# A change to a kernel

A Trainium2 kernel in raw Bass. Each change is traced through the code before it is run; then its result is given, and at the end why.

## The inputs

From the reference program:

~~~python
kernel_name = 'mk_seq_preln_d1_jaxref_r8_f59ed2'
_drawn_inputs = setup_inputs
def setup_inputs(seed: int=0):
    np.random.seed(seed)
    _w = jnp.asarray
    def _L0_attn_setup():
        import jax, jax.numpy as jnp
        import numpy as np
        NUM_HEADS = 16
        def _stablemax3_s(x):
            pos = 1.0 + x * (1.0 + 0.5 * x * (1.0 + x / 3.0))
            neg = 1.0 / (1.0 - x * (1.0 - 0.5 * x * (1.0 - x / 3.0)))
            return jnp.where(x >= 0, pos, neg)
        def stablemax3(logits, axis=-1):
            logits = logits - jnp.max(logits, axis=axis, keepdims=True)
            s = _stablemax3_s(logits)
            return s / jnp.sum(s, axis=axis, keepdims=True)
        key = jax.random.key(seed)
        k1, k2, k3 = jax.random.split(key, 3)
        B, S, D = (2, 256, 128)
        x = jax.random.normal(k1, (B, S, D), dtype=jnp.float32)
        w_qkv = jax.random.normal(k2, (3 * D, D), dtype=jnp.float32) * 0.02
        w_out = jax.random.normal(k3, (D, D), dtype=jnp.float32) * 0.02
        b_out = jnp.zeros((D,), dtype=jnp.float32)
        return {'x': x, 'w_qkv': w_qkv, 'w_out': w_out, 'b_out': b_out}
    _L0_attn_in = _L0_attn_setup()
    def _L0_ffn_setup():
        import jax, jax.numpy as jnp
        import numpy as np
        B, S, D, F, E, K = (4, 256, 128, 512, 4, 2)
        key = jax.random.key(seed)
        k = jax.random.split(key, 6)
        x = jax.random.normal(k[0], (B, S, D), jnp.float32)
        router_w = jax.random.normal(k[1], (D, E), jnp.float32) * D ** (-0.5)
        router_b = jnp.zeros((E,), jnp.float32)
        w1 = jax.random.normal(k[2], (E, D, F), jnp.float32) * 0.02
        w3 = jax.random.normal(k[3], (E, D, F), jnp.float32) * 0.02
        w2 = jax.random.normal(k[4], (E, F, D), jnp.float32) * 0.02
        return {'x': x, 'router_w': router_w, 'router_b': router_b, 'w1': w1, 'w3': w3, 'w2': w2}
    _L0_ffn_in = _L0_ffn_setup()
    _d = {'L0_attn_x': _L0_attn_in['x'], 'L0_attn_w_qkv': _L0_attn_in['w_qkv'], 'L0_attn_w_out': _L0_attn_in['w_out'], 'L0_attn_b_out': _L0_attn_in['b_out'], 'L0_ffn_router_w': _L0_ffn_in['router_w'], 'L0_ffn_router_b': _L0_ffn_in['router_b'], 'L0_ffn_w1': _L0_ffn_in['w1'], 'L0_ffn_w3': _L0_ffn_in['w3'], 'L0_ffn_w2': _L0_ffn_in['w2']}
    _x0 = _d['L0_attn_x']
    _d['L0_attn_x'] = jax.random.normal(jax.random.fold_in(jax.random.key(seed), 1), (32, 256, 128), dtype=_x0.dtype)
    del _x0
    return _d
def setup_inputs(seed=0):
    import zlib
    import numpy as np
    out = dict(_drawn_inputs(seed))
    spreads = {'L0_attn_b_out': (0.0, 0.1), 'L0_ffn_router_b': (0.0, 0.8)}
    factors = {'L0_attn_w_qkv': 8.0,
     'L0_attn_w_out': 8.0,
     'L0_ffn_router_w': 8.0,
     'L0_ffn_w1': 6.373,
     'L0_ffn_w3': 6.343,
     'L0_ffn_w2': 6.352}
    for name, (base, spread) in spreads.items():
        noise = np.random.default_rng([zlib.crc32(name.encode()), seed]).standard_normal(out[name].shape)
        drawn = base * np.exp(spread * noise) if base else spread * noise
        out[name] = jnp.asarray(drawn.astype(out[name].dtype))
    for name, factor in factors.items():
        out[name] = (out[name] * factor).astype(out[name].dtype)
    return out
~~~

## The kernel

This version passes the check below. Parts that the changes do not touch are left out, as marked.

~~~python
import concourse.bass as bass
from concourse import mybir
from contextlib import ExitStack
def attention_then_experts_kernel(nc: bass.Bass, x: bass.AP, w_qkv: bass.AP, w_out: bass.AP, b_out: bass.AP,
                                  router_w: bass.AP, router_b: bass.AP, w1: bass.AP, w3: bass.AP, w2: bass.AP,
                                  out: bass.AP):
    F32 = mybir.dt.float32
    F32R = mybir.dt.float32r
    ALU = mybir.AluOpType
    ACT = mybir.ActivationFunctionType
    AX = mybir.AxisListType
    B, S, D = x.shape
    E, _, F = w1.shape
# ... lines 14 to 34 left out
    with ctx:
# ... lines 36 to 41 left out
        w1_hi = sb("w1_hi", [128, E, F], F32R)
        w1_lo = sb("w1_lo", [128, E, F], F32R)
        w3_hi = sb("w3_hi", [128, E, F], F32R)
# ... lines 45 to 49 left out
        earlier = sb("earlier", [128, E, E])
# ... lines 51 to 112 left out
        misc = ctx.enter_context(nc.psum_tensor("misc", [128, 512], F32))
# ... lines 114 to 126 left out
        ld_w1 = sem("ld_w1")
        ld_w3 = sem("ld_w3")
# ... lines 129 to 148 left out
        xnT_full = sem("xnT_full")
        xnT_ok = sem("xnT_ok")
# ... lines 151 to 160 left out
        stacked = [sem(f"stacked{i}") for i in range(2)]
        s_full = sem("s_full")
        s_used = sem("s_used")
# ... lines 164 to 209 left out
        STACKED = 16 * 12
# ... lines 211 to 214 left out
        def has(i, off):
            return not isinstance(i, int) or 0 <= no(i, off) < B
# ... lines 217 to 219 left out
        def settled(n):
            return not isinstance(n, int) or n >= 2
# ... lines 222 to 267 left out
        def _(sp):
# ... lines 269 to 285 left out
            def first_half(i, off):
# ... lines 287 to 289 left out
                split, scratch_read, w_used = value(n + 2), value(pair_count(i, off, STACKED)), value(U * n)
# ... lines 291 to 296 left out
                if has(i, off + 1):
                    after(sp, qk_ok, split)
                    after(sp, stacked[1 - par], scratch_read)
# ... lines 300 to 313 left out
                if has(i, off + 1):
# ... lines 315 to 334 left out
                    for r, part in enumerate((1, 3, 1, 3)):
                        if isinstance(i, int) and n == -1:
                            continue
                        sp.dma_start(stack_rows(k_stack[par], r), stack_part(part)).then_inc(stacked[par], 16)
                    for r, part in enumerate((0, 0, 2, 2)):
                        for j in range(2):
                            sp.dma_start(pad_rows(q_pad[par], r, j), pad_part(part, j)).then_inc(stacked[par], 16)
# ... lines 342 to 378 left out
        def _(pool):
# ... lines 380 to 404 left out
            def first_half(i, off):
# ... lines 406 to 417 left out
                if isinstance(i, int) and no(i, off) == 0:
                    low_weights(0, w1_lo, w1_hi)
                if isinstance(i, int) and no(i, off) == 1:
                    low_weights(1, w3_lo, w3_hi)
# ... lines 422 to 435 left out
            def second_half(i, off):
# ... lines 437 to 473 left out
                if has(i, off - 1):
# ... lines 475 to 482 left out
                    if settled(no(i, off)) and has(i, off + 2):
# ... lines 484 to 548 left out
        def _(act):
            def first_half(i, off):
# ... lines 551 to 569 left out
                if isinstance(i, int) and n == -1:
# ... lines 571 to 579 left out
                    for r, part in enumerate((1, 3, 1, 3)):
                        nc.scalar.dma_start(stack_rows(k_stack[0], r), stack_part(part)).then_inc(stacked[0], 16)
# ... lines 582 to 595 left out
                    act.wait_ge(attnT_full, m + 1)
                    after(act, res_full, m)
                    nc.scalar.copy(attn_T[:], misc[:, 0:S]).then_inc(attnT_ok, 1)
                early = isinstance(i, int) and n == 1
                square(0)
                square(1)
                if settled(n):
                    if has(i, off + 1):
                        values_copied()
                    silu(1)
                    values_T_copied()
                    square(2)
                    silu(2)
                    square(3)
                    silu(3)
                    square(4)
                    silu(4)
                    square(5)
                    silu(5)
                    square(6)
                    attention_T_copied()
                    silu(6)
                    square(7)
                    silu(7)
                    return
                if early:
                    square(2)
                    square(3)
                    square(4)
                if has(i, off + 1):
                    values_copied()
                if has(i, off - 1):
                    values_T_copied()
                silu(1)
                if not early:
                    square(2)
                silu(2)
                if not early:
                    square(3)
                silu(3)
                if not early:
                    square(4)
                silu(4)
                square(5)
                if early:
                    square(6)
                if has(i, off - 1):
                    attention_T_copied()
                silu(5)
                if not early:
                    square(6)
                silu(6)
                square(7)
                silu(7)
            def second_half(i, off):
                n = no(i, off)
                if has(i, off - 2) or n == -2:
                    act.preload_act_table_set("natural_log_exp_and_others")
                def high_weights(k, hi):
                    nc.scalar.copy(hi[:].rearrange("p e f -> p (e f)"),
                                   hid[:, NB // 2 * k:NB // 2 * (k + 1), :].rearrange("p n t -> p (n t)")
                                   ).then_inc(w_hi_ok, 1)
                def log_of(g):
                    act.wait_ge(poly_ok, U * n + C * (g + 1))
                    nc.scalar.activation(poly[:, C * g:C * (g + 1), :], poly[:, C * g:C * (g + 1), :], ACT.Ln,
                                         bias=two[:]).then_inc(ln_ok, 1)
                def weights_of(g):
                    act.wait_ge(ln_ok, G * n + g + 1)
                    nc.scalar.activation(poly[:, C * g:C * (g + 1), :], poly[:, C * g:C * (g + 1), :], ACT.Exp,
                                         scale=-1.0).then_inc(p_ok, 1)
                if has(i, off):
                    log_of(0)
                if settled(n):
                    log_of(1)
                lo, hi = (0 if has(i, off - 1) else C), (2 * C if has(i, off + 2) else C)
                if lo < hi:
                    k = n + 2
                    s = slice(lo, hi)
                    act.wait_ge(agg_ok, k + 1)
                    nc.scalar.activation(ln_var[:, s], mean_var[:, s, 1], ACT.Ln, bias=eps_all[:, 0:1]).then_inc(lnv_ok, 1)
# ... lines 676 to 691 stand in the diff
                    weights_of(1)
                    log_of(3)
                    weights_of(2)
                    weights_of(3)
                for g in range(G):
                    if settled(n):
                        break
                    if has(i, off) and g < G - 1:
                        log_of(g + 1)
                    if has(i, off):
                        weights_of(g)
                if has(i, off - 1):
                    m = n - 1
# ... lines 705 to 713 stand in the diff
                    act.wait_ge(a_full, k + 1)
                    after(act, hid_ok, k - 1 if u > 1 else k - u)
                    nc.scalar.activation(silu_a[:, u % 2, :], late_set(m, u)[0], ACT.Silu).then_inc(silu_ok, 1)
                m, k, s = B - 1, B + 2, slice(0, C)
                act.preload_act_table_set("silu_and_others")
                act.wait_ge(pv_full, G * B)
                act.wait_ge(oq_full, B - 1)
                nc.scalar.copy(o_T[:], pv).then_inc(o_ok, 1)
                silu(LATE, 0)
                silu(LATE, 1)
                act.wait_ge(attnT_full, B)
                act.wait_ge(res_full, B - 1)
                nc.scalar.copy(attn_T[:], misc[:, 0:S]).then_inc(attnT_ok, 1)
                silu(LATE, 2)
                silu(LATE, 3)
                act.preload_act_table_set("natural_log_exp_and_others")
                act.wait_ge(var_ok, k + 1)
                nc.scalar.activation(ln_var[:, s], var_eps[:, s], ACT.Ln).then_inc(lnv_ok, 1)
                act.wait_ge(lnv_ok, k + 1)
                act.wait_ge(rstd_ok, k)
                nc.scalar.activation(rstd0[:, s], ln_var[:, s], ACT.Exp, scale=-0.5).then_inc(rstd0_ok, 1)
                act.preload_act_table_set("silu_and_others")
                for u in range(4, UP):
                    silu(LATE, u)
                for u in range(UP):
                    silu(m, u)
                act.preload_act_table_set("natural_log_exp_and_others")
                act.wait_ge(shift_ok, m + 1)
                act.wait_ge(gates_ok, GATE * m)
                nc.scalar.activation(exp_l[:], shifted[:], ACT.Exp).then_inc(exp_ok, 1)
            act.wait_ge(consts_v, 1)
            act.wait_ge(consts_ok, 3)
            over_batches(act, first_half, second_half)
            drain()
        @block.vector
        def _(dve):
            nc.vector.memset(two[:], 2.0).then_inc(consts_v, 1)
            def projections():
                dve.wait_ge(wT_full, 1)
                by_part = misc[:].rearrange("p (s d) -> p s d", s=4)
                for part, factor in ((0, 1.0), (1, -SCALE), (2, 1.0), (3, 1.0)):
                    nc.vector.tensor_scalar(proj_T[:, part, :], by_part[:, part, :], factor, None,
                                            ALU.mult).then_inc(proj_ok, 1)
            def blank_values(par):
                nc.vector.memset(v_pad[par][:], 0.0).then_inc(consts_v, 1)
                dve.wait_ge(consts_v, 2 + 2 * par)
                nc.vector.memset(v_pad[par][:, :, :, 16 + HD], 1.0).then_inc(consts_v, 1)
            def input_statistics(m):
                dve.wait_ge(x_loaded, 16 * (m + 1))
                for c in range(C):
                    nc.vector.bn_stats(stats[:, C + c, :], x_in[:, c, :])
            def attention_added(i, off):
                n = no(i, off)
                m, par = n - 1, (off - 1) % 2
                dve.wait_ge(res_full, m + 1)
                dve.wait_ge(xres_ok, m + 1)
                after(dve, stored[par], pair_count(i, off - 3, 16))
                for c in range(C):
                    nc.vector.tensor_tensor(y_acc[par][:, c, :], misc[:, c * D:(c + 1) * D],
                                            x_resb[:, c, :], ALU.add).then_inc(y_ok, 1)
            def first_half(i, off):
                n = no(i, off)
                def hidden(u):
                    k = UP * (n - 2) + u
                    dve.wait_ge(b_full, k + 1)
                    dve.wait_ge(silu_ok, k + 1)
                    if u == 0:
                        after(dve, down_full, n - 2)
                    nc.vector.tensor_tensor(hid[:, 2 * u:2 * u + 2, :].rearrange("p a t -> p (a t)"),
                                            silu_a[:, u % 2, :], b_bank[u], ALU.mult).then_inc(hid_ok, 1)
                def polynomial(u):
                    k = U * n + u
                    dve.wait_ge(sq_ok, k + 1)
                    if u % C == 0:
                        after(dve, pv_full, G * (n - 1) + u // C + 1)
                    nc.vector.scalar_tensor_tensor(poly[:, u, :], w_sq[:, u % 2, :], 3.0,
                                                   distance_buf(n, u),
                                                   ALU.add, ALU.mult).then_inc(poly_ok, 1)
                if isinstance(i, int) and n == -2:
                    input_statistics(0)
# ... lines 794 to 809 left out
                if settled(n):
# ... lines 811 to 837 left out
            def second_half(i, off):
# ... lines 839 to 936 left out
                if settled(n):
# ... lines 938 to 1130 left out
        def _(pe):
# ... lines 1132 to 1170 left out
            def up_a_unit(i, off, u):
# ... lines 1172 to 1175 left out
                up(u, up_a, w1_hi, w1_lo, a_full)
            def up_b_unit(i, off, u):
# ... lines 1178 to 1187 left out
                up(u, b_bank[u], w3_hi, w3_lo, b_full)
            def late_operand(m):
                return (xn2_hi[:], xn2_lo[:]) if m == LATE else (q_tile[:, 0, :], q_tile[:, 1, :])
            def late_up_a(m, u):
# ... lines 1192 to 1197 left out
                up(u, late_set(m, u)[0], w1_hi, w1_lo, a_full, late_operand(m))
            def late_up_b(m, u):
                if m > LATE or u > 2:
                    pe.wait_ge(hid_ok, late_used(m, u))
                up(u, late_set(m, u)[1], w3_hi, w3_lo, b_full, late_operand(m))
            def distances(i, off, u):
                m, par = no(i, off), off % 2
                if u == 0:
                    pe.wait_ge(s_used, U * (m + 1))
                    pe.wait_ge(stacked[par], pair_count(i, off, STACKED))
# ... lines 1208 to 1220 left out
            def first_half(i, off):
# ... lines 1222 to 1277 left out
                if settled(n):
# ... lines 1279 to 1343 left out
                if has(i, off - 2):
                    up_a_unit(i, off - 2, 6)
                output_projection()
                spares(2)
                distance(7)
                spares(10)
                if has(i, off - 2):
                    up_a_unit(i, off - 2, 7)
                    up_b_unit(i, off - 2, 6)
                    up_b_unit(i, off - 2, 7)
            def second_half(i, off):
                n = no(i, off)
                if isinstance(i, int) and n == 1:
                    pe.wait_ge(split_ok, 2)
                    pe.wait_ge(ld_bias, 16 * 3)
                def scores(g):
                    m, par = n + 1, (off + 1) % 2
                    if isinstance(i, int) and m == 0:
                        pe.wait_ge(first_tiled[min(g, 2)], TILED)
                    if g == 0:
                        after(pe, poly_ok, U * m)
                        after(pe, tiled, TILED * m)
                    else:
                        if g == 1 and has(i, off - 2):
                            pe.wait_ge(hid_ok, UP * (n - 1))
                        if g == 1 and has(i, off - 1):
                            pe.wait_ge(o_ok, n)
                        pe.wait_ge(s_used, U * m + 2 * g - 1)
                    for c in range(C):
                        for h in range(4):
                            rows, at = slice(TILE * h, TILE * (h + 1)), (C * (h % 2) + c) * S
                            op = nc.tensor.matmul(score_buf[2 * g + h // 2][:, at:at + S],
                                                  q_tile[rows, g, c * 128:(c + 1) * 128],
                                                  k_tile[rows, g, :], start=True, stop=True)
                            if c == C - 1 and h % 2:
                                op.then_inc(s_full, 1)
                def down(c, e):
                    if not has(i, off - 2):
                        return
                    m = n - 2
                    if c == 0 and e == 0:
                        if isinstance(i, int) and m == 0:
                            pe.wait_ge(ld_experts, 16)
                        pe.wait_ge(hid_ok, UP * (m + 1) - 1)
                    if c == 0:
                        pe.wait_ge(gated, UP * m + FB // 2 * (e + 1))
                    for f in range(FB):
                        last = nc.tensor.matmul(up_b[:, c * D:(c + 1) * D], hid[:, FB * e + f, c * 128:(c + 1) * 128],
                                                w2_sb[:, FB * e + f, :], start=(e == 0 and f == 0),
                                                stop=(e == E - 1 and f == FB - 1))
                    if e == E - 1 and c == C - 1:
                        last.then_inc(down_full, 1)
                def score(g):
                    if has(i, off + 1):
                        scores(g)
                def router_operand():
                    m = n - 1
                    pe.wait_ge(xn2_ok, m + 1)
                    pe.wait_ge(y_ok, C * (m + 1))
                    for c in range(C):
                        last = nc.tensor.transpose(misc[:, c * 128:(c + 1) * 128], xn2[:, c, :], ident[:])
                    last.then_inc(xn2T_full, 1)
                def queries_operand():
                    m = n + 2
                    pe.wait_ge(xn_ok, m + 1)
                    after(pe, v_ok, m)
                    if has(i, off - 1):
                        pe.wait_ge(xn2_out, n)
                    for c in range(C):
                        last = nc.tensor.transpose(misc[:, S + c * 128:S + (c + 1) * 128], xn[:, c, :], ident[:])
                    last.then_inc(xnT_full, 1)
                def router_logits():
                    m = n - 1
                    pe.wait_ge(xn2_out, m + 1)
                    after(pe, acc_ok, m)
                    for c in range(C):
                        cs = slice(c * 128, (c + 1) * 128)
                        last = nc.tensor.matmul(router_out[:, c, :], xn2_T[:, cs], rw[:], start=True, stop=True)
                    last.then_inc(lg_full, 1)
                def maxima_T():
# ... lines 1424 to 1430 stand in the diff
                                                   mx[:].rearrange("p h c -> p (h c)"), ident[:], start=True, stop=True)
                    last.then_inc(mT_full, 1)
                def queries_and_keys():
                    m = n + 2
                    pe.wait_ge(xnT_ok, m + 1)
                    if has(i, off + 1) and not (isinstance(i, int) and m == 1):
                        pe.wait_ge(m_ok, n + 2)
                    dst = qk_out_of(m)
                    if settled(n):
                        if isinstance(i, int) and n == 2:
                            pe.wait_ge(proj_split_ok, 2)
                        pe.wait_ge(xn_lo_ok, n - 1)
                        for s in range(2):
                            last = exact(dst[:, s * S:(s + 1) * S], (proj_hi[:, s, :], proj_lo[:, s, :]),
                                         (xn_split[:, 0, :], xn_split[:, 1, :]))
                        last.then_inc(qk_full, 1)
                        return
                    nc.tensor.matmul(dst[:, 0:S], proj_T[:, 0, :], xn_T[:], start=True, stop=True)
                    nc.tensor.matmul(dst[:, S:2 * S], proj_T[:, 1, :], xn_T[:], start=True,
                                     stop=True).then_inc(qk_full, 1)
                filling = isinstance(i, int) and -1 <= n <= 1
                if settled(n):
                    score(0)
                    down(0, 0)
                    down(0, 1)
                    score(1)
                    down(0, 2)
                    down(0, 3)
                    down(1, 0)
                    score(2)
                    down(1, 1)
                    down(1, 2)
                    router_operand()
                    score(3)
                    down(1, 3)
                    if has(i, off + 2):
                        queries_operand()
                    weighted_values(i, off, 0)
                    weighted_values(i, off, 1)
                    if has(i, off + 1):
                        maxima_T()
                    router_logits()
                    up_a_unit(i, off - 1, 0)
                    if has(i, off + 2):
                        queries_and_keys()
                    if isinstance(i, int) and n == B - 1:
                        up_b_unit(i, off - 1, 0)
                        late_up_a(LATE, 1)
                        late_up_b(LATE, 1)
                    weighted_values(i, off, 2)
                    if not (isinstance(i, int) and n == B - 1):
                        up_b_unit(i, off - 1, 0)
                    return
                if isinstance(i, int) and n == -1:
                    spare_products(up_b, 18)
                score(0)
                if filling:
                    spare_products(up_b, 4)
                down(0, 0)
                down(0, 1)
                down(0, 2)
                score(1)
                if filling:
                    spare_products(up_b, 4)
                down(0, 3)
                down(1, 0)
                score(2)
                if filling:
                    spare_products(up_b, 4)
                down(1, 1)
                if has(i, off - 1):
                    router_operand()
                down(1, 2)
                score(3)
                if isinstance(i, int) and n <= 0:
                    queries_operand()
# ... lines 1507 to 1512 stand in the diff
                    maxima_T()
                    spare_products(up_b, 3)
                    queries_and_keys()
                if has(i, off):
                    weighted_values(i, off, 0)
                if has(i, off) and not (isinstance(i, int) and n == 0):
# ... lines 1519 to 1525 stand in the diff
                if isinstance(i, int) and n == -1:
                    spare_products(up_a, 14)
                if has(i, off - 1):
                    up_a_unit(i, off - 1, 0)
                if has(i, off - 1):
                    up_b_unit(i, off - 1, 0)
                if has(i, off + 2) and not (isinstance(i, int) and -1 <= n <= 0):
                    queries_and_keys()
                if isinstance(i, int) and n == B - 1:
                    late_up_a(LATE, 1)
                    late_up_b(LATE, 1)
                if has(i, off) and not (isinstance(i, int) and n == 0):
                    weighted_values(i, off, 2)
            def drain():
                m = B - 1
                def ups(b, u):
                    late_up_a(b, u)
                    late_up_b(b, u)
                def down(b, e):
                    pe.wait_ge(hid_ok, UP * b + FB // 2 * (e + 1) + (1 if b == LATE and e == 0 else 0))
                    if b == LATE and e == E - 1:
                        pe.wait_ge(lg_ok, B)
                    if b > LATE and e == 0:
                        pe.wait_ge(summed, C * (E - 1))
                    if b > LATE and e == E - 1:
                        pe.wait_ge(acc_ok, B - 1)
                    for c in range(C):
                        for f in range(FB):
                            last = nc.tensor.matmul(late_expert(c, e), hid[:, FB * e + f, c * 128:(c + 1) * 128],
                                                    w2_sb[:, FB * e + f, :], start=(f == 0), stop=(f == FB - 1))
                    last.then_inc(late_down, 1)
                weighted_values(m // 2, m % 2, 3)
                late_up_a(LATE, 2)
                pe.wait_ge(o_ok, B)
                pe.wait_ge(xn2_out, m)
                for c in range(C):
                    for a in range(G // 2):
                        at = (c * G // 2 + a) * 128
                        last = nc.tensor.transpose(misc[:, at:at + 128], o_T[:, a, c * 128:(c + 1) * 128], ident[:])
                last.then_inc(oq_full, 1)
                late_up_b(LATE, 2)
                late_up_a(LATE, 3)
                pe.wait_ge(attn_ok, B)
                for c in range(C):
                    last = nc.tensor.transpose(misc[:, c * 128:(c + 1) * 128], attn[:, c, :], ident[:])
                last.then_inc(attnT_full, 1)
                late_up_b(LATE, 3)
                pe.wait_ge(attnT_ok, B)
                for c in range(C):
                    last = nc.tensor.matmul(misc[:, c * D:(c + 1) * D], attn_T[:, c * 128:(c + 1) * 128],
                                            proj_T[:, 3, :], start=True, stop=True)
                last.then_inc(res_full, 1)
                ups(LATE, 4)
                down(LATE, 0)
                ups(LATE, 5)
                pe.wait_ge(xn2_ok, B)
                pe.wait_ge(y_ok, C * B)
                for c in range(C):
                    last = nc.tensor.transpose(misc[:, c * 128:(c + 1) * 128], xn2[:, c, :], ident[:])
                last.then_inc(xn2T_full, 1)
                ups(LATE, 6)
                pe.wait_ge(xn2_out, B)
                for c in range(C):
                    last = nc.tensor.matmul(late_router[:, c, :], xn2_T[:, c * 128:(c + 1) * 128], rw[:],
                                            start=True, stop=True)
                last.then_inc(lg_full, 1)
                down(LATE, 1)
                ups(LATE, 7)
                down(LATE, 2)
                ups(m, 0)
                ups(m, 1)
                down(LATE, 3)
                for e in range(E - 1):
                    ups(m, 2 * e + 2)
                    ups(m, 2 * e + 3)
                    down(m, e)
                down(m, E - 1)
            over_batches(pe, first_half, second_half)
            drain()
_INS = ['L0_attn_x', 'L0_attn_w_qkv', 'L0_attn_w_out', 'L0_attn_b_out', 'L0_ffn_router_w', 'L0_ffn_router_b',
# ... lines 1606 to 1625 left out
~~~

## The check

Each version is built for the chip and then run in the instruction-level simulator with its race detector on. The run must end, and the outputs must be finite and agree with the reference within bounds. A version can fail by a data race, a semaphore race, a deadlock, NaN or inf, wrong values, a read of memory that it has not written, or a refusal by the build. The simulator fills memory that was never written with NaN and refuses most reads of bytes that still belong to an earlier tile.

## Change 1, to the kernel above

~~~diff
--- before.py
+++ after.py
@@ -676,16 +676,18 @@
                     act.wait_ge(lnv_ok, k + 1)
                     after(act, rstd_ok, k)
                     nc.scalar.activation(rstd0[:, s], ln_var[:, s], ACT.Exp, scale=-0.5).then_inc(rstd0_ok, 1)
-                if isinstance(i, int) and n == -1:
-                    act.wait_ge(stacked[0], STACKED)
+                if isinstance(i, int) and n == -2:
                     nc.scalar.dma_start(hid[:, 0:NB // 2, :].rearrange("p (e k) t -> p e (k t)", e=E),
                                         w1.rearrange("e d f -> d e f")).then_inc(ld_w1, 16)
                     nc.scalar.dma_start(hid[:, NB // 2:NB, :].rearrange("p (e k) t -> p e (k t)", e=E),
                                         w3.rearrange("e d f -> d e f")).then_inc(ld_w3, 16)
+                if isinstance(i, int) and n == -1:
+                    act.wait_ge(ld_w1, 16)
+                    high_weights(0, w1_hi)
                     act.wait_ge(xnT_full, 2)
                     nc.scalar.copy(xn_T[:], misc[:, S:2 * S]).then_inc(xnT_ok, 1)
-                    act.wait_ge(ld_w1, 16)
-                    high_weights(0, w1_hi)
+                    act.wait_ge(ld_w3, 16)
+                    high_weights(1, w3_hi)
                 if settled(n):
                     log_of(2)
                     weights_of(0)
@@ -705,9 +707,6 @@
                     act.wait_ge(shift_ok, m + 1)
                     after(act, gates_ok, GATE * m)
                     nc.scalar.activation(exp_l[:], shifted[:], ACT.Exp).then_inc(exp_ok, 1)
-                if isinstance(i, int) and n == 0:
-                    act.wait_ge(ld_w3, 16)
-                    high_weights(1, w3_hi)
             def drain():
                 def silu(m, u):
                     k = UP * m + u
@@ -1424,7 +1423,7 @@
                     pe.wait_ge(s_used, U * (n + 2))
                     if has(i, off - 1):
                         pe.wait_ge(xn2_out, n)
-                    if settled(n) and has(i, off + 2):
+                    if settled(n) and has(i, off + 2) or isinstance(i, int) and n == -1:
                         pe.wait_ge(xnT_ok, n + 3)
                     for part in range(2):
                         last = nc.tensor.matmul(misc[32 * part:32 * (part + 1), 0:128],
@@ -1507,6 +1506,7 @@
                 down(1, 3)
                 if isinstance(i, int) and n == -1:
                     spare_products(up_b, 3)
+                    maxima_T()
                     queries_and_keys()
                 if isinstance(i, int) and n == 0:
                     spare_products(up_b, 12)
@@ -1519,7 +1519,7 @@
                     weighted_values(i, off, 1)
                 if has(i, off + 2) and not (isinstance(i, int) and n <= 0):
                     queries_operand()
-                if has(i, off + 1) and not (isinstance(i, int) and n == 0):
+                if has(i, off + 1) and not (isinstance(i, int) and -1 <= n <= 0):
                     maxima_T()
                 if has(i, off - 1):
                     router_logits()
~~~

### Trace

1. Hunks in order.
   - ACT second half: the loads of `w1` and `w3` into `hid` move from n=-1 to n=-2, and `act.wait_ge(stacked[0], STACKED)` goes. At n=-1, `high_weights(0, w1_hi)` precedes the `xn_T` copy. `high_weights(1, w3_hi)` follows the copy.
   - ACT, n=0: the old wait on `ld_w3` and the `w3_hi` copy are removed.
   - PE `maxima_T`: at n=-1 it also waits `xnT_ok >= n+3`.
   - PE, n=-1: `maxima_T()` is inserted before `queries_and_keys()`.
   - PE: the later call to `maxima_T()` is excluded at n=-1.

2. Does anything read `hid` before its bytes arrive? ACT issues both DMAs at n=-2. At n=-1 it runs `act.wait_ge(ld_w1, 16)` before reading blocks 0 to NB/2-1, and `act.wait_ge(ld_w3, 16)` before the rest. Each semaphore receives one increment of 16. The Trainium skill's DMA page says that the full 16 means all data has landed, so both reads are ordered. Two separate semaphores also avoid two DMAs filling one count.

3. Do other users of `hid` collide? The DVE product `hidden(u)` has index `UP * (n - 2) + u`, so its first batch is reached at n=2. PE `down` returns unless `has(i, off-2)`, so it also starts at n=2. Pool calls `low_weights` at n=0 and n=1 with `w1_hi` and `w3_hi`. An early staging use of `hid` could stand only in omitted lines; none is printed. The two DMAs write disjoint halves.

4. What did the removed wait on `stacked[0]` protect? That semaphore counts 12 DMAs into `k_stack[0]` and `q_pad[0]`. Neither is written by the weight loads. PE still has `pe.wait_ge(stacked[par], pair_count(...))` before distances, so the readers of those tiles keep their own order.

5. Does the count of `w_hi_ok` change meaning? `high_weights(0)` gives 1 and `high_weights(1)` gives 2, both on ACT in that order, as before. Value 2 merely comes earlier. `w1_hi` and `w3_hi` are separate `sb` tensors, each written once.

6. ACT at n=-1 must reach `xnT_ok = 2`. It waits for `ld_w1`, a DMA already issued by itself, then `xnT_full >= 2`. PE issues `queries_operand()` for n <= 0 before the new `maxima_T()`, giving m=1 and the second `xnT_full`. PE then waits `xnT_ok >= 2`, which ACT's copy raises. No cycle appears among these lines.

7. Does the early `maxima_T` overwrite `misc` under ACT? It writes `misc[0:64, 0:128]`, while ACT reads `misc[:, S:2*S]`, columns 256 to 511 of the same bank. The Trainium skill's PSUM page says any two engines on one bank and quadrant collide. The new `xnT_ok` wait puts the write after ACT's read, and that closes this access.

8. `maxima_T` also waits `s_used >= U*(n+2)`, which is U at n=-1. The last score unit for batch 0, `score(3)`, precedes it on PE. Could the consumer wait for `qk_full = 2` before the last `s_used`? The DVE lines that would decide are omitted. The printed PE code at n=0 uses the same sequence: scores, maxima, then queries and keys.

9. Does `queries_and_keys` at m=1 now overwrite unread maxima? It has `if has(i, off + 1) and not (isinstance(i, int) and m == 1): pe.wait_ge(m_ok, n + 2)`, so no `m_ok` wait occurs at m=1. If `qk_out_of(1)` were `misc`, its 512 columns would cover columns 0 to 127, which are being read for the maxima. The body of `qk_out_of` is omitted.

10. The old order bears on step 9. There, `maxima_T` followed `queries_and_keys` at n=-1 with only `s_used >= U` as its wait. Had the destination been `misc`, the maxima would have overwritten queries and keys unless their copy preceded the last `s_used`. The function takes `m`, and m=1 is singled out in the wait, which fits a destination outside `misc`. That is an inference. With such a destination the swap is harmless; with `misc` it would race or stall.

11. Does a trip get `maxima_T` twice or never? At n=-1 it runs once (new call), at n=0 once (existing call), at n=1 once through the later condition, and settled trips are unchanged. `mT_full` advances once per batch, as before.

12. The riskiest access is the m=1 projection without `m_ok`; the printed lines favour a separate bank but do not prove it. The moved loads and copies are closed by `ld_w1`, `ld_w3` and `xnT_ok`. The forecast is a pass, with a data race on `misc` as the main alternative.

Verdict before the run: it passes the check (chance of passing: 66 in 100).

### Result

The version passed the check. It also gave the right result on a Trainium2 chip.

## Why change 1 passed

A near version failed with a data race:

~~~text
PsumBankConflict: PSUM bank conflict (core 0): Activation READ(misc) and the earlier PE WRITE(misc) both use PSUM bank 7, partitions 0-31, and nothing orders them: the earlier instruction is PE instruction #78 and engine Activation is only synchronized with PE instructions through #74.
Prior Instruction I-3827 :  PE Matmult wait:S[s_used]>=8 out=[dt.float32@misc_set:[[512, 32], [1, 128]]] in=[dt.float32@ident_set:[[128, 128], [1, 128]], dt.float32@mx_set:[[32, 128], [1, 32]]] start_tensor_calc=True stop_tensor_calc=True tile_size=(128, 32) tile_position=(0, 0) 
[cut]
~~~

From that version to this one:

~~~diff
--- before.py
+++ after.py
@@ -1424,5 +1424,5 @@
                     if has(i, off - 1):
                         pe.wait_ge(xn2_out, n)
-                    if settled(n) and has(i, off + 2):
+                    if settled(n) and has(i, off + 2) or isinstance(i, int) and n == -1:
                         pe.wait_ge(xnT_ok, n + 3)
                     for part in range(2):
~~~

The change moves `maxima_T()` at n=-1 to directly after `queries_operand()` and `spare_products(up_b, 3)`, ahead of `queries_and_keys()`. PE then writes `misc[32 * part:32 * (part + 1), 0:128]` while ACT may still run `nc.scalar.copy(xn_T[:], misc[:, S:2 * S])`. The columns are disjoint, but `misc` is `[128, 512]` F32, one 2 KiB bank, and both touch partitions 0-31. In the old order `queries_and_keys()` came first on PE and its `pe.wait_ge(xnT_ok, m + 1)` held the later maxima behind ACT's copy. After the swap that protection is gone, and `pe.wait_ge(s_used, U * (n + 2))` says nothing of the copy.

The added condition `or isinstance(i, int) and n == -1` restores it: `pe.wait_ge(xnT_ok, n + 3)` waits for 2, the increment of ACT's `xn_T` copy. The near version differs only there. Its message shows that case: a PE Matmult out of `mx_set` and `ident_set` into `misc`, with `wait:S[s_used]>=8`, against an Activation read of `misc` in bank 7, partitions 0-31. The value 8 fits n=-1 if U is 8; that the read is the `xn_T` copy is likely, as the message does not print it. The rule, that any two engines on one bank and quadrant need ordering, is on the Trainium skill's PSUM page and in the message.

The trace in hindsight. The forecast was right. Step 7 decided it: it found the bank shared by disjoint columns and the `xnT_ok` wait that orders it. Step 8 is right that the printed PE code at n=0 has the same order of scores, maxima, then queries and keys; at n=0, as in the new code at n=-1, `queries_operand()` and spare products stand between `score(3)` and `maxima_T()`. Steps 8, 9 and 10 rested on left-out lines, the DVE consumer and `qk_out_of`; step 3 on the absence of an early user of `hid`. The pass settles these for the simulator. Step 12 ranked the projection without `m_ok` above the place the near version shows to be fragile.

To carry over. To carry over: when a PE write to a PSUM bank is moved ahead of a call that waited for another engine's read of that bank, check that the write now carries that wait itself or is ordered against that read in another way, even where the columns are disjoint.
